# A change to a kernel

A Trainium2 kernel in raw Bass. Each change is traced through the code before it is run; then its result is given, and at the end why.

## The inputs

From the reference program:

~~~python
kernel_name = 'mk_seq_postln_d1_jaxref_r8_c23313'
_drawn_inputs = setup_inputs
def setup_inputs(seed: int=0):
    np.random.seed(seed)
    _w = jnp.asarray
    def _L0_attn_setup():
        import math
        import jax, jax.numpy as jnp
        import numpy as np
        B, C, D = (4, 256, 128)
        DQ = DV = 64
        H = 16
        key = jax.random.key(seed)
        kx, kq, kk, kv, kw = jax.random.split(key, 5)
        x = jax.random.normal(kx, (B, C, D), dtype=jnp.float32)
        Q = jax.random.normal(kq, (DQ, D, H), dtype=jnp.float32) / math.sqrt(D)
        K = jax.random.normal(kk, (DQ, D, H), dtype=jnp.float32) / math.sqrt(D)
        V = jax.random.normal(kv, (DV, D, H), dtype=jnp.float32) / math.sqrt(D)
        W = jax.random.normal(kw, (D, DV, H), dtype=jnp.float32) / math.sqrt(DV)
        return {'x': x, 'Q': Q, 'K': K, 'V': V, 'W': W}
    _L0_attn_in = _L0_attn_setup()
    def _L0_ffn_setup():
        import jax, jax.numpy as jnp
        import numpy as np
        B, T, C, H, E, K = (4, 128, 128, 512, 8, 2)
        key = jax.random.key(seed)
        ks = jax.random.split(key, 5)
        scale = 0.02
        return {'x': jax.random.normal(ks[0], (B, T, C), dtype=jnp.float32), 'Wg': jax.random.normal(ks[1], (C, E), dtype=jnp.float32) * scale, 'W1': jax.random.normal(ks[2], (E, C, H), dtype=jnp.float32) * scale, 'W3': jax.random.normal(ks[3], (E, C, H), dtype=jnp.float32) * scale, 'W2': jax.random.normal(ks[4], (E, H, C), dtype=jnp.float32) * scale}
    _L0_ffn_in = _L0_ffn_setup()
    _d = {'L0_attn_x': _L0_attn_in['x'], 'L0_attn_Q': _L0_attn_in['Q'], 'L0_attn_K': _L0_attn_in['K'], 'L0_attn_V': _L0_attn_in['V'], 'L0_attn_W': _L0_attn_in['W'], 'L0_ffn_Wg': _L0_ffn_in['Wg'], 'L0_ffn_W1': _L0_ffn_in['W1'], 'L0_ffn_W3': _L0_ffn_in['W3'], 'L0_ffn_W2': _L0_ffn_in['W2']}
    _x0 = _d['L0_attn_x']
    _d['L0_attn_x'] = jax.random.normal(jax.random.fold_in(jax.random.key(seed), 1), (32, 256, 128), dtype=_x0.dtype)
    del _x0
    return _d
def setup_inputs(seed=0):
    import zlib
    import numpy as np
    out = dict(_drawn_inputs(seed))
    spreads = {}
    factors = {'L0_attn_Q': 8.0,
     'L0_attn_K': 8.0,
     'L0_ffn_Wg': 7.786,
     'L0_ffn_W1': 6.866,
     'L0_ffn_W3': 6.826,
     'L0_ffn_W2': 6.834}
    for name, (base, spread) in spreads.items():
        noise = np.random.default_rng([zlib.crc32(name.encode()), seed]).standard_normal(out[name].shape)
        drawn = base * np.exp(spread * noise) if base else spread * noise
        out[name] = jnp.asarray(drawn.astype(out[name].dtype))
    for name, factor in factors.items():
        out[name] = (out[name] * factor).astype(out[name].dtype)
    return out
~~~

## The kernel

This version passes the check below. Parts that the changes do not touch are left out, as marked.

~~~python
from contextlib import ExitStack
import concourse.bass as bass
from concourse import mybir
F32 = mybir.dt.float32
F32R = mybir.dt.float32r
BF16 = mybir.dt.bfloat16
I32 = mybir.dt.int32
U32 = mybir.dt.uint32
ALU = mybir.AluOpType
ACT = mybir.ActivationFunctionType
AX = mybir.AxisListType
P = 128
BIG = 1.0e30
EPS = 1e-05
def wait_alone(eng, met, *waits):
    waits = [(s, c if isinstance(c, int) else eng.to_reg(c)) for s, c in waits]
    eng.wait_ge(met, 1)
    for s, c in waits:
        if not isinstance(c, int) or c > 0:
            eng.wait_ge(s, c)
def attention_phase(nc, ctx, keep, xT, x, wq, wk, wv, wz, wg, w1, w3, w2, x1_dram, slot_list):
    NB, C, D = x.shape
    N = NB * C
    E = wg.shape[1]
    F = w1.shape[2]
# ... lines 26 to 32 stand in the diff
    TRIPS = NB // 2
    SCALE = 1.0 / P
    RAW = 8
    REGION = N
    def sb(name, shape, dt=F32):
        return ctx.enter_context(nc.sbuf_tensor(name, shape, dt))
# ... lines 39 to 57 stand in the diff
    stats = [sb(f"stats{i}", [P, TC, 6]) for i in range(2)]
    mv = [sb(f"mv{i}", [P, TC, 2]) for i in range(2)]
    veps = [sb(f"veps{i}", [P, TC]) for i in range(2)]
    rstd = [sb(f"rstd{i}", [P, TC]) for i in range(2)]
    x1_cur = [sb(f"x1_cur{i}", [P, TC, D]) for i in range(2)]
    x1T_sb = sb("x1T_sb", [P, C])
    wg_sb = sb("wg_sb", [P, E])
    lg = sb("lg", [P, GROUPS // 2, E])
# ... lines 66 to 69 left out
    desc = sb("desc", [P, GROUPS // 2, E])
    desc_i = sb("desc_i", [P, GROUPS // 2, E], I32)
    onehot = sb("onehot", [P, GROUPS // 2, 2, E])
    onehot_b = sb("onehot_b", [P, GROUPS // 2, 2, E], BF16)
    gap = sb("gap", [P, GROUPS // 2])
    egap = sb("egap", [P, GROUPS // 2])
    egap1 = sb("egap1", [P, GROUPS // 2])
    place = sb("place", [P, GROUPS, E])
# ... lines 78 to 84 stand in the diff
    ones_b = sb("ones_b", [P, P], BF16)
    x1_cen = [sb(f"x1_cen{i}", [P, TC, D]) for i in range(2)]
    neghalf = sb("neghalf", [P, TC])
# ... lines 88 to 100 stand in the diff
    xt_landed = [sem(f"xt_landed{i}") for i in range(2)]
# ... lines 102 to 109 stand in the diff
    pT_done = sem("pT_done")
    pT_evac = sem("pT_evac")
    rinv_done = sem("rinv_done")
# ... lines 113 to 119 stand in the diff
    bn_done = sem("bn_done")
    stats_done = sem("stats_done")
    veps_done = sem("veps_done")
    rstd_done = sem("rstd_done")
# ... lines 124 to 130 left out
    route_step = sem("route_step")
    onehot_ready = sem("onehot_ready")
    gap_ready = sem("gap_ready")
    egap_ready = sem("egap_ready")
# ... lines 135 to 144 stand in the diff
    f_hi_done = sem("f_hi_done")
    f_ready = sem("f_ready")
    x1_stored = [sem(f"x1_stored{i}") for i in range(2)]
    block = ctx.enter_context(nc.Block())
    def wait(eng, s, count):
        if not isinstance(count, int) or count > 0:
            eng.wait_ge(s, count)
# ... lines 152 to 156 left out
    class At:
        def __init__(self, i, k, first, last):
            self.i, self.k, self.first, self.last = i, k, first, last
            self.kb, self.hp = k // NP, k % NP
        def pair(self, off):
            return self.i * (2 * NP) + (self.k + off)
        def has(self, off):
            return (not self.first or self.k + off >= 0) and (not self.last or self.k + off < 2 * NP)
        def batch(self, off):
            return self.i * 2 + (self.kb + off)
        def has_batch(self, off):
            return (not self.first or self.kb + off >= 0) and (not self.last or self.kb + off < 2)
        def u_piece(self):
            off = 1 if self.hp >= U_LAG else 0
            if self.has_batch(off) and not (self.first and self.kb + off == 0):
                return off, (self.hp - U_LAG) % UC
            return None
        def has_route(self, hp):
            return self.k % (2 * NP) == hp and not (self.first and self.k < 2 * NP)
        def trip(self):
            return self.i + (self.k // (2 * NP) - 1)
        def hp_of(self, off):
            return (self.k + off) % NP
        def par(self, off):
            return (self.k + off) % 2
        def bpar(self, off):
            return (self.kb + off) % 2
    def trips(eng, step, tail):
        for k in range(2 * NP):
            step(At(0, k, True, False))
        with eng.Fori(1, TRIPS - 1) as i:
            for k in range(2 * NP):
# ... lines 189 to 202 stand in the diff
            sp.dma_start(x_res[j][:], x[bass.ds(b, 1)].rearrange("b (t p) d -> p (b t) d", p=P)).then_inc(xr_landed[j], 16)
        def step(at):
            if at.hp != 0:
                return
            if at.has_batch(2):
                wait(sp, xt_split, at.batch(1))
                load_xT(at.batch(2), at.bpar(2))
            if at.has_batch(-1):
                wait(sp, x1_ready, at.batch(0))
                sp.dma_start(x1_dram[bass.ds(at.batch(-1), 1)].rearrange("b (t p) d -> p (b t) d", p=P),
                             x1_cur[at.bpar(-1)][:]).then_inc(x1_stored[at.bpar(-1)], 16)
            if at.has_batch(1):
                wait(sp, r_ready, at.batch(0))
# ... lines 216 to 218 left out
        sp.dma_start(wg_sb[:], wg).then_inc(wg_landed, 16)
        trips(sp, step, 1 + NP)
        for j in range(2):
            sp.wait_ge(x1_stored[j], 16 * TRIPS)
    @block.gpsimd
    def _(pool):
        nc.gpsimd.memset(ident[:], 0.0).then_inc(consts, 1)
        nc.gpsimd.memset(mask[:], 0.0).then_inc(consts, 1)
        nc.gpsimd.memset(tri[:], 1.0).then_inc(consts, 1)
        nc.gpsimd.memset(ones_b[:], 1.0).then_inc(consts, 1)
        nc.gpsimd.memset(neghalf[:], -0.5).then_inc(consts, 1)
        nc.gpsimd.memset(eps[:], EPS).then_inc(consts, 1)
        pool.wait_ge(consts, 6)
        nc.gpsimd.affine_select(out=ident[:], in_=ident[:], compare_op=ALU.not_equal, fill=1.0, base=0,
                                pattern=[[-1, P]], channel_multiplier=1).then_inc(consts, 1)
        nc.gpsimd.affine_select(out=mask[:, P:], in_=mask[:, P:], compare_op=ALU.is_ge, fill=BIG, base=0,
                                pattern=[[-1, P]], channel_multiplier=1).then_inc(consts, 1)
        nc.gpsimd.affine_select(out=tri[:], in_=tri[:], compare_op=ALU.is_gt, fill=0.0, base=0,
                                pattern=[[1, P]], channel_multiplier=-1).then_inc(consts, 1)
        rows = slot_list.shape[0] // P
        nc.gpsimd.memset(blank[:], 0).then_inc(blank_ready, 1)
# ... lines 240 to 248 stand in the diff
        def load_piece(n):
            m, e = pieces[n]
            pool.dma_start(raw_piece(n), (w1, w3)[m][e]).then_inc(f_landed[n % RAW], 16)
        def split_piece(n):
            m, e = pieces[n]
            pool.wait_ge(f_hi_done, n + 1)
            nc.gpsimd.tensor_tensor(w_lo[m][:, e], raw_piece(n), w_hi[m][:, e].bitcast(F32), ALU.subtract).then_inc(f_ready, 1)
# ... lines 256 to 273 stand in the diff
        def step(at):
# ... lines 275 to 282 stand in the diff
                return
            if at.has_batch(-1):
                j = at.bpar(-1)
                b = at.batch(-1)
                wait(pool, stats_done, b + 1)
                if not (at.first and at.kb < 3):
                    wait(pool, x1_stored[j], at.i * 16 + ((at.kb - 1) // 2) * 16)
                nc.gpsimd.tensor_tensor(veps[j][:], mv[j][:, :, 1], eps[:], ALU.add).then_inc(veps_done, 1)
                pool.wait_ge(veps_done, b + 1)
                nc.gpsimd.tensor_tensor(rstd[j][:], veps[j][:], neghalf[:], ALU.pow).then_inc(rstd_done, 1)
                pool.wait_ge(rstd_done, b + 1)
                nc.gpsimd.tensor_tensor(x1_cen[j][:], r_sb[j][:], mv[j][:, :, 0:1].to_broadcast([P, TC, D]),
                                        ALU.subtract).then_inc(cen_done, 1)
# ... lines 296 to 325 stand in the diff
            act.wait_ge(u_done, b * UC + (c + 1))
            if c == 0:
                wait(act, z_step, (b - 1) * NP)
            t, quarter = c % 2, c // 2
            nc.scalar.activation(u_sb[j][:, t, quarter * 512:quarter * 512 + 512], M[:], ACT.Copy).then_inc(u_evac, 1)
        def step(at):
            if at.has(0):
                n = at.pair(0)
                j = at.par(0)
                wait(act, pT_done, n - 1)
# ... lines 336 to 346 stand in the diff
                    act.wait_ge(f_landed[n % RAW], n // RAW * 16 + 16)
                    nc.scalar.activation(w_hi[m][:, e], raw_piece(n), ACT.Copy).then_inc(f_hi_done, 1)
            if at.hp == 4 and at.has_batch(-1):
                act.wait_ge(x1T_done, at.batch(0))
                wait(act, logits_done, at.batch(-1))
                nc.scalar.activation(x1T_sb[:], Z[at.bpar(-1)][:, 0:C], ACT.Copy).then_inc(x1T_evac, 1)
            if at.has_route(CHOOSE):
                act.wait_ge(gap_ready, at.trip() + 1)
                wait(act, entry_ready, at.trip())
                nc.scalar.activation(egap[:], gap[:], ACT.Exp).then_inc(egap_ready, 1)
            if at.hp == NP - 1 and at.has_batch(2):
                xt_high(at.batch(2), at.bpar(2), (at.i + (at.kb + 2) // 2) * 16 + 16)
            if at.u_piece():
# ... lines 360 to 388 stand in the diff
                n = at.pair(-1)
# ... lines 390 to 407 stand in the diff
                dve.wait_ge(xr_landed[j], (at.i + (at.kb - 1) // 2) * 16 + 16)
                wait(dve, x1_ready, b - 1)
                nc.vector.tensor_tensor(r_sb[j][:], Z[j][:, 0:TC * D].rearrange("p (t d) -> p t d", t=TC), x_res[j][:],
                                        ALU.add).then_inc(r_ready, 1)
                dve.wait_ge(r_ready, b + 1)
# ... lines 413 to 415 left out
                wait_alone(dve, consts, (bn_done, b + 1))
# ... lines 417 to 419 left out
            if at.hp == 5 and at.has_batch(-1):
                jt = at.bpar(-1) * TC
                dve.wait_ge(logits_done, at.batch(0))
                nc.vector.tensor_copy(lg[:, jt:jt + TC], Z[at.bpar(-1)][:, 0:TC * E].rearrange("p (t e) -> p t e", e=E)).then_inc(lg_ready, 1)
# ... lines 424 to 430 stand in the diff
            n = [0]
            def link(ins):
                n[0] += 1
                ins.then_inc(route_step, 1)
                dve.wait_ge(route_step, t * STEPS + n[0])
            def first_of(values, c):
                link(nc.vector.tensor_reduce(top[:, c], values[:], AX.X, ALU.max))
                link(nc.vector.tensor_tensor(eq[:], values[:], top[:, c].unsqueeze(2).to_broadcast([P, T4, E]), ALU.is_equal))
# ... lines 439 to 443 left out
            wait(dve, place_ready, t)
# ... lines 445 to 448 left out
            wait(dve, egap_ready, t)
            nc.vector.tensor_tensor(gap[:], top[:, 1], top[:, 0], ALU.subtract).then_inc(gap_ready, 1)
            assert n[0] == 11
        def assign(t, prefix):
            n = [11]
            def link(ins):
                n[0] += 1
                ins.then_inc(route_step, 1)
                dve.wait_ge(route_step, t * STEPS + n[0])
            counts = prefix[:, 0:(GROUPS + 1) * E].rearrange("p (g e) -> p g e", e=E)
            dve.wait_ge(prefix_done, t + 1)
            wait(dve, entry_next, t)
            link(nc.vector.tensor_tensor(place[:], counts[:, 0:GROUPS], count[:].unsqueeze(1).to_broadcast([P, GROUPS, E]), ALU.add))
            link(nc.vector.tensor_tensor(place[:], place[:], onehot[:].rearrange("p t c e -> p (t c) e"), ALU.mult))
            nc.vector.tensor_tensor(count[:], count[:], counts[:, GROUPS], ALU.add).then_inc(place_ready, 1)
            link(nc.vector.tensor_reduce(slot_f[:], place[:], AX.X, ALU.add))
            nc.vector.tensor_copy(slot_u[:], slot_f[:])
            dve.wait_ge(egap_ready, t + 1)
            link(nc.vector.tensor_scalar(egap1[:], egap[:], 1.0, None, ALU.add))
            w = entry[:].rearrange("p (t c) w -> p t c w", c=2)[:, :, :, 2].bitcast(F32)
            link(nc.vector.reciprocal(w[:, :, 0], egap1[:]))
            nc.vector.tensor_tensor(w[:, :, 1], w[:, :, 0], egap[:], ALU.mult).then_inc(entry_ready, 1)
            assert n[0] == STEPS
# ... lines 472 to 483 stand in the diff
        def project(at, off):
            n = at.pair(off)
            cols = slice(at.hp_of(off) * P, at.hp_of(off) * P + P)
# ... lines 487 to 517 stand in the diff
            j = at.par(off)
            hp = at.hp_of(off)
            b_off = (at.k + off) // NP - at.kb
            b = at.batch(b_off)
            jb = at.bpar(b_off)
            wait_u = hp % 2 == 0
            if wait_u:
                pe.wait_ge(u_evac, b * UC + (hp + 2))
            if hp == 0:
                wait(pe, r_ready, b - 1)
# ... lines 528 to 536 stand in the diff
            wait(pe, u_evac, b * UC + c)
            pe.wait_ge(xt_split, b + 1)
            t, quarter = c % 2, c // 2
            cols = slice(quarter * 512, quarter * 512 + 512)
            rows = slice(t * P, t * P + P)
            nc.tensor.matmul(M[:], xT_hi[j][:, rows], wvz_hi[:, cols], start=True, stop=False)
            nc.tensor.matmul(M[:], xT_lo[j][:, rows], wvz_hi[:, cols], start=False, stop=False)
            nc.tensor.matmul(M[:], xT_hi[j][:, rows], wvz_lo[:, cols], start=False, stop=True).then_inc(u_done, 1)
        def step(at):
            if at.has(0):
                scores(at)
            if at.has(1):
                project(at, 1)
            b, hp = at.batch(0), at.hp
# ... lines 551 to 558 stand in the diff
                last.then_inc(x1T_done, 1)
            if hp == 5 and at.has_batch(-1):
                pe.wait_ge(x1T_evac, b)
                for t in range(TC):
                    last = nc.tensor.matmul(aux[:, t * E:t * E + E], x1T_sb[:, t * P:t * P + P], wg_sb[:], start=True, stop=True)
# ... lines 564 to 571 stand in the diff
                for g in range(GROUPS):
                    last = nc.tensor.matmul(aux[:, (g + 1) * E:(GROUPS + 1) * E].rearrange("p (g e) -> p g e", e=E), ones_b[:],
                                            oh[:, g:g + 1].to_broadcast([P, GROUPS - g, E]), start=False,
                                            stop=(g == GROUPS - 1), skip_group_check=True)
                last.then_inc(prefix_done, 1)
            if at.has(-1):
                transpose_p(at, -1)
            if at.has(-2):
                values(at, -2)
            if at.u_piece():
# ... lines 582 to 595 stand in the diff
def experts_phase(nc, ctx, keep, x1, slot_list, y):
    w1_hi, w3_hi = keep["w_hi"]
    w1_lo, w3_lo = keep["w_lo"]
    w2 = keep["w2"]
    count = keep["count"]
    E, F = w1_hi.shape[1:]
    N = x1.shape[0] * x1.shape[1]
    D = x1.shape[2]
    A = F // P
    REGION = N
    RING = 8
    LAG = 6
    TILES = 2 * N // P + E
    TRIPS = TILES // RING
    assert TRIPS * RING == TILES
    def sb(name, shape, dt=F32):
        return ctx.enter_context(nc.sbuf_tensor(name, shape, dt))
    def ps(name):
        return ctx.enter_context(nc.psum_tensor(name, [P, 512], F32))
    def sem(name):
        return ctx.enter_context(nc.semaphore(name))
    ident = sb("ident2", [P, P])
# ... lines 618 to 633 left out
    entry = [sb(f"slots{i}", [P, 3], U32) for i in range(RING)]
# ... lines 635 to 644 left out
    consts = sem("consts2")
# ... lines 646 to 661 left out
    block = ctx.enter_context(nc.Block())
    def wait(eng, s, value):
        if not isinstance(value, int) or value > 0:
            eng.wait_ge(s, value)
    class At:
        def __init__(self, i, k, first, last):
            self.i, self.k, self.first, self.last = i, k, first, last
        def tile(self, off):
            return self.i * RING + (self.k + off)
        def has(self, off):
            return (not self.first or self.k + off >= 0) and (not self.last or self.k + off < RING)
        def ring(self, off, n=RING):
            return (self.k + off) % n
        def use(self, off):
            return self.i + (self.k + off) // RING
# ... lines 677 to 687 left out
    def _(sp):
        def load_slots(at, off):
            r = at.ring(off)
            wait(sp, y_stored, (at.tile(off) - RING + 1) * 16)
            row = sp.value_load(table[0:1, 0, bass.ds(at.tile(off), 1)], min_val=0, max_val=E * REGION)
            sp.dma_start(entry[r][:], slot_list[bass.ds(row, P)]).then_inc(slots_landed[r], 16)
        sp.wait_ge(table_ready, 1)
        trips(sp, lambda at: at.has(0) and load_slots(at, 0), 0)
    @block.gpsimd
    def _(pool):
        nc.gpsimd.memset(ident[:], 0.0).then_inc(consts, 1)
        pool.wait_ge(consts, 1)
        nc.gpsimd.affine_select(out=ident[:], in_=ident[:], compare_op=ALU.not_equal, fill=1.0, base=0,
                                pattern=[[-1, P]], channel_multiplier=1).then_inc(consts, 1)
        nc.gpsimd.iota(base_i[:], pattern=[[REGION, E]], base=0, channel_multiplier=0).then_inc(iotas, 1)
        nc.gpsimd.iota(slot_i[:], pattern=[[1, TILES], [0, E]], base=0, channel_multiplier=0).then_inc(iotas, 1)
        def step(at):
            if at.has(0):
                r = at.ring(0)
                wait_alone(pool, consts, (slots_landed[r], at.use(0) * 16 + 16), (xT_done, at.tile(0) - RING + 1))
                nc.gpsimd.indirect_dma_start(out=xg[r][:], out_offset=None, in_=x1.rearrange("b c d -> (b c) d"),
                                             in_offset=bass.IndirectOffsetOnAxis(ap=entry[r][:, 0:1], axis=0)
# ... lines 710 to 718 left out
    def _(act):
        def x_high(at, off):
            act.wait_ge(xT_done, at.tile(off + 1))
            wait(act, up_done, at.tile(off) - RING + 1)
            nc.scalar.activation(xg_hi[at.ring(off)][:], XT[:, 0:P], ACT.Copy).then_inc(xT_hi_done, 1)
        def step(at):
            if at.has(0):
                j = at.ring(0, 2)
                act.wait_ge(up_done, at.tile(1))
                wait(act, hid_ready, at.tile(-1))
# ... lines 729 to 731 left out
            if at.has(-2):
                act.wait_ge(down_done, at.tile(-1))
                wait(act, y_stored, (at.tile(-2) - RING + 1) * 16)
                r = at.ring(-2)
                nc.scalar.activation(y_sb[r][:], YO[:, 0:D], ACT.Copy, scale=entry[r][:, 2:3].bitcast(F32)).then_inc(y_ready, 1)
            if at.has(-1):
                j = at.ring(-1, 2)
                act.wait_ge(hidT_done, at.tile(0))
                wait(act, down_done, at.tile(-2))
# ... lines 741 to 745 left out
    def _(dve):
# ... lines 747 to 776 left out
        def step(at):
            if at.has(0):
                j = at.ring(0, 2)
                dve.wait_ge(gate_done, at.tile(1))
                wait(dve, hidT_done, at.tile(-1))
# ... lines 782 to 788 left out
    def _(pe):
        def transpose_x(at, off):
            r = at.ring(off)
            pe.wait_ge(x_gathered[r], at.use(off) * 16 + 16)
            wait(pe, xT_split, at.tile(off))
# ... lines 794 to 796 left out
        def up(at):
# ... lines 798 to 800 left out
            wait(pe, hid_ready, at.tile(-1))
# ... lines 802 to 807 left out
        def transpose_hid(at, off):
            j = at.ring(off, 2)
            pe.wait_ge(hid_ready, at.tile(off + 1))
            wait(pe, hidT_evac, at.tile(off))
# ... lines 812 to 814 left out
        def down(at, off):
# ... lines 816 to 818 left out
            wait(pe, y_ready, at.tile(off))
# ... lines 820 to 838 left out
def finish_phase(nc, ctx, x1, y, out):
    NB, C, D = x1.shape
    N = NB * C
    TB = 4
    STEPS = N // (P * TB)
    def sb(name, shape, dt=F32):
        return ctx.enter_context(nc.sbuf_tensor(name, shape, dt))
    def sem(name):
        return ctx.enter_context(nc.semaphore(name))
    R = 4
# ... lines 849 to 861 left out
    consts = sem("consts3")
    landed = [sem(f"landed{i}") for i in range(R)]
# ... lines 864 to 872 left out
    block = ctx.enter_context(nc.Block())
    def rows(a, n):
# ... lines 875 to 877 left out
    def _(sp):
        for n in range(STEPS):
            r = n % R
            if n >= R:
                sp.wait_ge(sum2, n - R + 1)
            sp.dma_start(xa[r][:], rows(xf, n)).then_inc(landed[r], 16)
            sp.dma_start(ya[r][:], rows(y, n)).then_inc(landed[r], 16)
            sp.dma_start(yb[r][:], rows(y[N:2 * N], n)).then_inc(landed[r], 16)
    @block.vector
    def _(dve):
        def shift(n):
            j = n % 2
            dve.wait_ge(rs_done, n + 1)
            nc.vector.scalar_tensor_tensor(out=nm[j][:], in0=mv[j][:, :, 0], scalar=-1.0, in1=rs[j][:], op0=ALU.mult,
                                           op1=ALU.mult).then_inc(nm_done, 1)
        for n in range(STEPS):
            r, j = n % R, n % 2
            dve.wait_ge(landed[r], n // R * 48 + 48)
            nc.vector.tensor_tensor(s1[j][:], xa[r][:], ya[r][:], ALU.add).then_inc(sum1, 1)
# ... lines 897 to 901 left out
            nc.vector.tensor_tensor(s2[j][:], s1[j][:], yb[r][:], ALU.add).then_inc(sum2, 1)
# ... lines 903 to 912 left out
    def _(pool):
        nc.gpsimd.memset(neghalf[:], -0.5).then_inc(consts, 1)
        nc.gpsimd.memset(eps[:], EPS).then_inc(consts, 1)
        pool.wait_ge(consts, 2)
        for n in range(STEPS):
            j = n % 2
            pool.wait_ge(mv_done, n + 1)
            nc.gpsimd.tensor_tensor(ve[j][:], mv[j][:, :, 1], eps[:], ALU.add).then_inc(ve_done, 1)
# ... lines 921 to 923 left out
    def _(act):
        for n in range(STEPS):
# ... lines 926 to 933 left out
            act.dma_start(rows(of, n), o[r][:]).then_inc(stored[r], 16)
        for r in range(R):
            act.wait_ge(stored[r], (STEPS - 1 - r) // R * 16 + 16)
def program(nc, xT, x, wq, wk, wv, wz, wg, w1, w3, w2, out):
    NB, C, D = x.shape
    N = NB * C
    E, _, F = w1.shape
    x1 = nc.dram_tensor("x1", [NB, C, D], F32).ap()
    slot_list = nc.dram_tensor("slot_list", [E * N + P, 3], U32).ap()
    y = nc.dram_tensor("y", [2 * N + E * N + P, D], F32).ap()
    with ExitStack() as ctx:
        def sb(name, shape, dt=F32):
            return ctx.enter_context(nc.sbuf_tensor(name, shape, dt))
# ... lines 947 to 958 left out
def kernel(**inputs):
    import numpy as _np
    import concourse.bacc as _bacc
    from concourse import mybir as _mybir
    from concourse.bass_utils import run_bass_kernel_spmd as _run
    x = _np.asarray(inputs["L0_attn_x"])
# ... lines 965 to 972 stand in the diff
        "w1": _np.asarray(inputs["L0_ffn_W1"]),
        "w3": _np.asarray(inputs["L0_ffn_W3"]),
        "w2": _np.asarray(inputs["L0_ffn_W2"]),
# ... lines 976 to 986 left out
~~~

## The check

Each version is built for the chip and then run in the instruction-level simulator with its race detector on. The run must end, and the outputs must be finite and agree with the reference within bounds. A version can fail by a data race, a semaphore race, a deadlock, NaN or inf, wrong values, a read of memory that it has not written, or a refusal by the build. The simulator fills memory that was never written with NaN and refuses most reads of bytes that still belong to an earlier tile.

## Change 1, to the kernel above

~~~diff
--- before.py
+++ after.py
@@ -26,7 +26,7 @@
     GROUPS = 2 * (C // P) * 2
     H, HD = 16, 64
     NP = H // 2
-    CHOOSE, ASSIGN, SCATTER = 7, NP + 3, NP + 4
+    CHOOSE, ASSIGN, SCATTER = NP - 2, NP, NP
     U_LAG = 2
     UC = 8
     TC = C // P
@@ -39,19 +39,19 @@
     def sem(name):
         return ctx.enter_context(nc.semaphore(name))
     w_raw = sb("w_raw", [P, 4, H * HD])
-    wq_hi, wq_lo = sb("wq_hi", [P, H * HD], F32R), sb("wq_lo", [P, H * HD], F32R)
-    wk_hi, wk_lo = sb("wk_hi", [P, H * HD], F32R), sb("wk_lo", [P, H * HD], F32R)
+    wqk_hi, wqk_lo = sb("wqk_hi", [P, H * D], F32R), sb("wqk_lo", [P, H * D], F32R)
     wvz_hi, wvz_lo = sb("wvz_hi", [P, H * D], F32R), sb("wvz_lo", [P, H * D], F32R)
     xT_raw = [sb(f"xT_raw{i}", [P, C]) for i in range(2)]
     xT_hi = [sb(f"xT_hi{i}", [P, C], F32R) for i in range(2)]
     xT_lo = [sb(f"xT_lo{i}", [P, C], F32R) for i in range(2)]
     x_res = [sb(f"x_res{i}", [P, TC, D]) for i in range(2)]
-    qk_sb = [sb(f"qk_sb{i}", [P, 2 * C]) for i in range(2)]
+    t_hi = [sb(f"t_hi{i}", [P, 2 * C], F32R) for i in range(2)]
+    t_lo = [sb(f"t_lo{i}", [P, 2 * C], F32R) for i in range(2)]
     nmax = [sb(f"nmax{i}", [P, 2, 2]) for i in range(2)]
-    p_sb = [sb(f"p_sb{i}", [P, 2, 384]) for i in range(2)]
-    pT_sb = [sb(f"pT_sb{i}", [P, 2, 384]) for i in range(2)]
+    p_sb = [sb(f"p_sb{i}", [P, 3 * C]) for i in range(2)]
+    pT_sb = [sb(f"pT_sb{i}", [P, 3 * C]) for i in range(2)]
     u_sb = [sb(f"u_sb{i}", [P, TC, H * D]) for i in range(2)]
-    wv_raw, wz_raw = (u_sb[1][0:HD, t].rearrange("v (h d) -> v h d", d=D) for t in range(2))
+    wv_raw, wz_raw, wk_raw, wq_raw = (u_sb[j][0:HD, t].rearrange("v (h d) -> v h d", d=D) for j in (1, 0) for t in range(2))
     rsum = [sb(f"rsum{i}", [P, 2, 2]) for i in range(2)]
     rinv = [sb(f"rinv{i}", [P, 2, 2]) for i in range(2)]
     r_sb = [sb(f"r_sb{i}", [P, TC, D]) for i in range(2)]
@@ -78,7 +78,7 @@
     slot_f = sb("slot_f", [P, GROUPS])
     slot_u = sb("slot_u", [P, GROUPS], U32)
     entry = sb("entry", [P, GROUPS, 3], U32)
-    entry_step = sb("entry_step", [P, GROUPS, 2], U32)
+    entry_step = sb("entry_step", [P, GROUPS, 2], I32)
     blank = sb("blank", [P, slot_list.shape[0] // P, 3], U32)
     region_i = sb("region_i", [P, E], I32)
     tri = sb("tri", [P, P], BF16)
@@ -88,13 +88,17 @@
     eps = sb("eps", [P, TC])
     ident = sb("ident", [P, P])
     mask = sb("mask", [P, 2 * P])
-    S = [ctx.enter_context(nc.psum_tensor(f"psS{i}", [P, 2, 512], F32)) for i in range(2)]
-    QK = ctx.enter_context(nc.psum_tensor("psQK", [P, 512], F32))
+    S = [ctx.enter_context(nc.psum_tensor(f"psS{i}", [P, 1024], F32)) for i in range(2)]
+    T = ctx.enter_context(nc.psum_tensor("psT", [P, 512], F32))
     Z = [ctx.enter_context(nc.psum_tensor(f"psZ{i}", [P, 512], F32)) for i in range(2)]
     M = ctx.enter_context(nc.psum_tensor("psM", [P, 512], F32))
-    WVZ = [S[n // 2][:, n % 2] for n in range(4)]
-    w_landed = sem("w_landed")
+    WQK = [S[n // 2][:, n % 2 * 512:n % 2 * 512 + 512] for n in range(4)]
+    WVZ = [T[:], Z[0][:], Z[1][:], M[:]]
+    SCORES = [[(h * C, C), (2 * C + h * P, P)] for h in range(2)]
+    BLOCKS = [[(2 * C + h * P, h * C, 0, 0), (h * C, h * C + P, 0, 1), (h * C + P, 2 * C + h * P, 1, 1)] for h in range(2)]
+    wqk_landed = sem("wqk_landed")
     wvz_landed = sem("wvz_landed")
+    wqk_done = sem("wqk_done")
     w_hi_done = sem("w_hi_done")
     w_ready = sem("w_ready")
     consts = sem("consts")
@@ -102,8 +106,9 @@
     xr_landed = [sem(f"xr_landed{i}") for i in range(2)]
     xt_hi_done = sem("xt_hi_done")
     xt_split = sem("xt_split")
-    qk_done = sem("qk_done")
-    qk_evac = sem("qk_evac")
+    t_done = sem("t_done")
+    t_hi_done = sem("t_hi_done")
+    t_split = sem("t_split")
     scores_done = sem("scores_done")
     max_done = sem("max_done")
     p_ready = sem("p_ready")
@@ -113,7 +118,6 @@
     p_scaled = sem("p_scaled")
     z_step = sem("z_step")
     wvz_done = sem("wvz_done")
-    wvz_hi_done = sem("wvz_hi_done")
     u_done = sem("u_done")
     u_evac = sem("u_evac")
     r_ready = sem("r_ready")
@@ -135,10 +139,9 @@
     prefix_done = sem("prefix_done")
     place_ready = sem("place_ready")
     entry_ready = sem("entry_ready")
-    scattered = sem("scattered")
     entry_next = sem("entry_next")
     blank_ready = sem("blank_ready")
-    blank_stored = sem("blank_stored")
+    lists_written = sem("lists_written")
     route_init = sem("route_init")
     f_landed = [sem(f"f_landed{i}") for i in range(RAW)]
     w2_landed = sem("w2_landed")
@@ -189,14 +192,14 @@
                 step(At(i, k, False, False))
         for k in range(2 * NP + tail):
             step(At(TRIPS - 1, k, False, True))
-    DRAIN = NP + 5
+    DRAIN = 2 * NP
     @block.sync
     def _(sp):
         def load_xT(b, j):
             sp.dma_start(xT_raw[j][:], xT[bass.ds(b, 1)].rearrange("b p c -> p (b c)")).then_inc(xt_landed[j], 16)
         load_xT(0, 0)
-        for n, w in enumerate((wq, wk)):
-            sp.dma_start(w_raw[:, n], w).then_inc(w_landed, 16)
+        for dst, w in ((wk_raw, wk), (wq_raw, wq)):
+            sp.dma_start(dst, w).then_inc(wqk_landed, 16)
         for dst, w in ((wv_raw, wv), (wz_raw, wz)):
             sp.dma_start(dst, w).then_inc(wvz_landed, 16)
         def load_x(b, j):
@@ -240,9 +243,10 @@
         pool.wait_ge(blank_ready, 1)
         nc.gpsimd.iota(blank[:, :, 1], pattern=[[1, rows]], base=2 * N, channel_multiplier=rows).then_inc(blank_ready, 1)
         pool.wait_ge(blank_ready, 2)
-        pool.dma_start(slot_list.rearrange("(p r) w -> p r w", r=rows), blank[:]).then_inc(blank_stored, 16)
-        nc.gpsimd.iota(entry[:, :, 0], pattern=[[P, GROUPS // 2], [0, 2]], base=0, channel_multiplier=1).then_inc(route_init, 1)
-        nc.gpsimd.iota(entry[:, :, 1], pattern=[[P, GROUPS // 2], [N, 2]], base=0, channel_multiplier=1).then_inc(route_init, 1)
+        pool.dma_start(slot_list.rearrange("(p r) w -> p r w", r=rows), blank[:]).then_inc(lists_written, 16)
+        for w, choice in ((0, 0), (1, N)):
+            nc.gpsimd.iota(entry[:, :, w].bitcast(I32), pattern=[[P, GROUPS // 2], [choice, 2]], base=-P * GROUPS // 2,
+                           channel_multiplier=1).then_inc(route_init, 1)
         nc.gpsimd.iota(entry_step[:], pattern=[[0, GROUPS * 2]], base=P * GROUPS // 2, channel_multiplier=0).then_inc(route_init, 1)
         nc.gpsimd.iota(desc_i[:], pattern=[[0, GROUPS // 2], [-1, E]], base=E, channel_multiplier=0).then_inc(route_init, 1)
         nc.gpsimd.iota(region_i[:], pattern=[[REGION, E]], base=0, channel_multiplier=0).then_inc(route_init, 1)
@@ -256,18 +260,27 @@
             if n + RAW < len(pieces):
                 pool.wait_ge(f_ready, n + 1)
                 load_piece(n + RAW)
-        def scatter(t):
-            wait_alone(pool, consts, (entry_ready, t + 1))
-            for g in range(GROUPS):
-                if g:
-                    wait_alone(pool, consts, (scattered, (t * GROUPS + g) * 16))
-                nc.gpsimd.indirect_dma_start(out=slot_list, out_offset=bass.IndirectOffsetOnAxis(ap=slot_u[:, g:g + 1], axis=0),
-                                             in_=entry[:, g], in_offset=None).then_inc(scattered, 16)
-            pool.wait_ge(scattered, (t + 1) * (GROUPS * 16))
-            nc.gpsimd.tensor_tensor(entry[:, :, 0:2], entry[:, :, 0:2], entry_step[:], ALU.add).then_inc(entry_next, 1)
+        def written(t, g):
+            return t * (GROUPS * 16) + (g + 1) * 16
+        def advance(t):
+            pool.wait_ge(lists_written, written(t, 0))
+            places = entry[:, :, 0:2].bitcast(I32)
+            nc.gpsimd.tensor_tensor(places, places, entry_step[:], ALU.add).then_inc(entry_next, 1)
+        def scatter(t, g):
+            wait_alone(pool, consts, (entry_ready, t + 1), (lists_written, written(t, g)))
+            nc.gpsimd.indirect_dma_start(out=slot_list, out_offset=bass.IndirectOffsetOnAxis(ap=slot_u[:, g:g + 1], axis=0),
+                                         in_=entry[:, g], in_offset=None).then_inc(lists_written, 16)
+        def scale(at):
+            n = at.pair(0)
+            j = at.par(0)
+            pool.wait_ge(rinv_done, n + 1)
+            for c, (o, w) in enumerate(SCORES[0]):
+                p = p_sb[j][:, o:o + 2 * w].rearrange("p (h k) -> p h k", h=2)
+                last = nc.gpsimd.tensor_tensor(p, p, rinv[j][:, :, c:c + 1].to_broadcast([P, 2, w]), ALU.mult)
+            last.then_inc(p_scaled, 1)
         def split(b, j, n_trip):
             pool.wait_ge(xt_landed[j], n_trip)
-            wait(pool, qk_done, (b - 1) * NP)
+            wait(pool, scores_done, (b - 1) * NP)
             wait(pool, u_done, (b - 1) * UC)
             pool.wait_ge(xt_hi_done, b + 1)
             nc.gpsimd.tensor_tensor(xT_lo[j][:], xT_raw[j][:], xT_hi[j][:].bitcast(F32), ALU.subtract).then_inc(xt_split, 1)
@@ -275,8 +288,12 @@
             if at.first and 2 * at.k < len(pieces):
                 for n in (2 * at.k, 2 * at.k + 1):
                     split_piece(n)
-            if at.has_route(SCATTER):
-                scatter(at.trip())
+            if at.has(0):
+                scale(at)
+            if at.has_route(CHOOSE):
+                advance(at.trip())
+            if at.k % (2 * NP) >= SCATTER and at.has_route(at.k % (2 * NP)):
+                scatter(at.trip(), at.k % (2 * NP) - SCATTER)
             if at.hp == NP - 1 and at.has_batch(2):
                 split(at.batch(2), at.bpar(2), (at.i + (at.kb + 2) // 2) * 16 + 16)
             if at.hp != 0:
@@ -296,30 +313,30 @@
                 pool.wait_ge(cen_done, b + 1)
                 nc.gpsimd.tensor_tensor(x1_cur[j][:], x1_cen[j][:], rstd[j][:].unsqueeze(2).to_broadcast([P, TC, D]),
                                         ALU.mult).then_inc(x1_ready, 1)
+        for n in range(RAW):
+            load_piece(n)
         split(0, 0, 16)
         split(1, 1, 16)
-        pool.wait_ge(w_ready, 2)
-        for n in range(RAW):
-            load_piece(n)
         for e in range(E):
             pool.dma_start(keep["w2"][:, e].rearrange("p (a c) -> p a c", c=D),
                            w2[e].rearrange("(a p) c -> p a c", p=P)).then_inc(w2_landed, 16)
-        pool.wait_ge(blank_stored, 16)
         pool.wait_ge(w2_landed, 16 * E)
         trips(pool, step, DRAIN)
+        pool.wait_ge(lists_written, written(TRIPS, 0))
     @block.scalar
     def _(act):
-        act.wait_ge(w_landed, 32)
-        for n, (hi, s) in enumerate(((wq_hi, -SCALE), (wk_hi, 1.0))):
-            nc.scalar.activation(hi[:], w_raw[:, n], ACT.Copy, scale=s).then_inc(w_hi_done, 1)
-        def qk_copy(at, off):
+        def w_high(ready, products, hi, scale):
+            act.wait_ge(ready, 1)
+            for q, product in enumerate(products):
+                nc.scalar.activation(hi[:, q * 512:q * 512 + 512], product, ACT.Copy, scale=scale).then_inc(w_hi_done, 1)
+        def t_high(at, off):
             n = at.pair(off)
-            act.wait_ge(qk_done, n + 1)
+            act.wait_ge(t_done, n + 1)
             wait(act, scores_done, n - 1)
-            nc.scalar.activation(qk_sb[at.par(off)][:], QK[:], ACT.Copy).then_inc(qk_evac, 1)
+            nc.scalar.activation(t_hi[at.par(off)][:], T[:], ACT.Copy).then_inc(t_hi_done, 1)
         def xt_high(b, j, n_trip):
             act.wait_ge(xt_landed[j], n_trip)
-            wait(act, qk_done, (b - 1) * NP)
+            wait(act, scores_done, (b - 1) * NP)
             wait(act, u_done, (b - 1) * UC)
             nc.scalar.activation(xT_hi[j][:], xT_raw[j][:], ACT.Copy).then_inc(xt_hi_done, 1)
         def u_copy(b, j, c):
@@ -336,11 +353,11 @@
                 wait(act, rinv_done, n - 1)
                 for h in range(2):
                     act.wait_ge(max_done, n * 4 + (h * 2 + 2))
-                    for c, (o, w) in enumerate(((0, 256), (256, 128))):
-                        nc.scalar.activation(p_sb[j][:, h, o:o + w], S[j][:, h, o:o + w], ACT.Exp, bias=nmax[j][:, h, c:c + 1],
+                    for c, (o, w) in enumerate(SCORES[h]):
+                        nc.scalar.activation(p_sb[j][:, o:o + w], S[j][:, o:o + w], ACT.Exp, bias=nmax[j][:, h, c:c + 1],
                                              scale=-1.0, accum_out=rsum[j][:, h, c:c + 1]).then_inc(p_ready, 1)
             if at.has(1):
-                qk_copy(at, 1)
+                t_high(at, 1)
             if at.first and 2 * at.k < len(pieces):
                 for n in (2 * at.k, 2 * at.k + 1):
                     m, e = pieces[n]
@@ -360,29 +377,35 @@
                 off, c = at.u_piece()
                 u_copy(at.batch(off), at.bpar(off), c)
         xt_high(0, 0, 16)
-        qk_copy(At(0, 0, True, False), 0)
+        w_high(wqk_done, WQK, wqk_hi, -SCALE)
+        w_high(wvz_done, WVZ, wvz_hi, 1.0 / H)
         xt_high(1, 1, 16)
-        act.wait_ge(wvz_done, 1)
-        for q in range(4):
-            cols = slice(q * 512, q * 512 + 512)
-            nc.scalar.activation(wvz_hi[:, cols], WVZ[q], ACT.Copy, scale=1.0 / H).then_inc(wvz_hi_done, 1)
+        t_high(At(0, 0, True, False), 0)
         for c in range(UC):
             u_copy(0, 0, c)
         trips(act, step, DRAIN)
     @block.vector
     def _(dve):
-        for n, (hi, lo, s) in enumerate(((wq_hi, wq_lo, -SCALE), (wk_hi, wk_lo, 1.0))):
-            dve.wait_ge(w_hi_done, n + 1)
-            nc.vector.scalar_tensor_tensor(out=lo[:], in0=w_raw[:, n], scalar=s, in1=hi[:].bitcast(F32),
-                                           op0=ALU.mult, op1=ALU.subtract).then_inc(w_ready, 1)
+        def w_low(products, hi, lo, scale, before):
+            for q, product in enumerate(products):
+                cols = slice(q * 512, q * 512 + 512)
+                dve.wait_ge(w_hi_done, before + q + 1)
+                nc.vector.scalar_tensor_tensor(out=lo[:, cols], in0=product, scalar=scale, in1=hi[:, cols].bitcast(F32),
+                                               op0=ALU.mult, op1=ALU.subtract).then_inc(w_ready, 1)
+        def t_low(at, off):
+            j = at.par(off)
+            dve.wait_ge(t_hi_done, at.pair(off + 1))
+            nc.vector.tensor_tensor(t_lo[j][:], T[:], t_hi[j][:].bitcast(F32), ALU.subtract).then_inc(t_split, 1)
+        w_low(WQK, wqk_hi, wqk_lo, -SCALE, 0)
+        w_low(WVZ, wvz_hi, wvz_lo, 1.0 / H, 4)
         def step(at):
             if at.has(0):
                 n = at.pair(0)
                 j = at.par(0)
                 wait_alone(dve, consts, (scores_done, n + 1), (p_ready, (n - 1) * 4))
                 for h in range(2):
-                    for c, (o, w) in enumerate(((0, 256), (256, 128))):
-                        s_ap = S[j][:, h, o:o + w]
+                    for c, (o, w) in enumerate(SCORES[h]):
+                        s_ap = S[j][:, o:o + w]
                         nc.vector.tensor_tensor_reduce(out=s_ap, in0=s_ap, in1=mask[:, 2 * P - w:], scale=1.0, scalar=3.0e38,
                                                        op0=ALU.add, op1=ALU.min, accum_out=nmax[j][:, h, c:c + 1]).then_inc(max_done, 1)
             if at.has(-1):
@@ -390,18 +413,15 @@
                 j = at.par(-1)
                 dve.wait_ge(pT_done, n + 1)
                 wait(dve, z_step, n - 1)
-                nc.vector.tensor_copy(pT_sb[j][:], S[j][:, :, 0:384]).then_inc(pT_evac, 1)
+                nc.vector.tensor_copy(pT_sb[j][:], S[j][:, 0:3 * C]).then_inc(pT_evac, 1)
+            if at.has(1):
+                t_low(at, 1)
             if at.has(0):
                 n = at.pair(0)
                 j = at.par(0)
                 dve.wait_ge(p_ready, n * 4 + 4)
+                wait(dve, p_scaled, n - 1)
                 nc.vector.reciprocal(rinv[j][:], rsum[j][:]).then_inc(rinv_done, 1)
-                dve.wait_ge(rinv_done, n + 1)
-                for h in range(2):
-                    for c, (o, w) in enumerate(((0, 256), (256, 128))):
-                        p = p_sb[j][:, h, o:o + w]
-                        last = nc.vector.tensor_scalar(p, p, rinv[j][:, h, c:c + 1], None, ALU.mult)
-                last.then_inc(p_scaled, 1)
             if at.hp == 2 and at.has_batch(-1):
                 b, j = at.batch(-1), at.bpar(-1)
                 dve.wait_ge(z_step, at.batch(0) * NP)
@@ -424,7 +444,7 @@
             if at.has_route(CHOOSE):
                 choose(at.trip())
             if at.has_route(ASSIGN):
-                assign(at.trip(), Z[at.bpar(-1)])
+                assign(at.trip(), Z[at.bpar(0)])
         T4 = GROUPS // 2
         STEPS = 16
         def choose(t):
@@ -472,12 +492,8 @@
         dve.wait_ge(route_init, 5)
         nc.vector.tensor_copy(desc[:], desc_i[:]).then_inc(route_init, 1)
         nc.vector.tensor_copy(count[:], region_i[:]).then_inc(route_init, 1)
-        for q in range(4):
-            cols = slice(q * 512, q * 512 + 512)
-            dve.wait_ge(wvz_hi_done, q + 1)
-            nc.vector.scalar_tensor_tensor(out=wvz_lo[:, cols], in0=WVZ[q], scalar=1.0 / H, in1=wvz_hi[:, cols].bitcast(F32),
-                                           op0=ALU.mult, op1=ALU.subtract).then_inc(w_ready, 1)
         dve.wait_ge(route_init, 7)
+        t_low(At(0, 0, True, False), 0)
         trips(dve, step, DRAIN)
     @block.tensor
     def _(pe):
@@ -487,31 +503,35 @@
             b_off = (at.k + off) // NP - at.kb
             if at.hp_of(off) == 0:
                 pe.wait_ge(xt_split, at.batch(b_off) + 1)
-            wait(pe, qk_evac, n)
+            wait(pe, t_split, n)
             j = at.bpar(b_off)
-            for o, hi, lo in ((0, wq_hi, wq_lo), (C, wk_hi, wk_lo)):
-                out = QK[:, o:o + C]
-                nc.tensor.matmul(out, hi[:, cols], xT_hi[j][:], start=True, stop=False)
-                nc.tensor.matmul(out, lo[:, cols], xT_hi[j][:], start=False, stop=False)
-                last = nc.tensor.matmul(out, hi[:, cols], xT_lo[j][:], start=False, stop=True)
-            last.then_inc(qk_done, 1)
+            for h in range(2):
+                out = T[:, h * C:h * C + C]
+                cols = slice((2 * at.hp_of(off) + h) * D, (2 * at.hp_of(off) + h + 1) * D)
+                nc.tensor.matmul(out, wqk_hi[:, cols], xT_hi[j][:], start=True, stop=False)
+                nc.tensor.matmul(out, wqk_hi[:, cols], xT_lo[j][:], start=False, stop=False)
+                last = nc.tensor.matmul(out, wqk_lo[:, cols], xT_hi[j][:], start=False, stop=True)
+            last.then_inc(t_done, 1)
         def scores(at):
             n = at.pair(0)
-            j = at.par(0)
+            j, jb = at.par(0), at.bpar(0)
             wait(pe, pT_evac, n - 1)
-            pe.wait_ge(qk_evac, n + 1)
-            for o, q0, nk in ((0, P, 2 * P), (2 * P, 0, P)):
-                for h in range(2):
-                    r = slice(h * HD, h * HD + HD)
-                    last = nc.tensor.matmul(S[j][:, h, o:o + nk], qk_sb[j][r, q0:q0 + P], qk_sb[j][r, C:C + nk], start=True, stop=True)
+            pe.wait_ge(t_split, n + 1)
+            for out, q0, nk in ((S[j][:, 0:2 * C], P, C), (S[j][:, 2 * C:3 * C], 0, P)):
+                x_hi, x_lo = (x[jb][:, q0:q0 + P] for x in (xT_hi, xT_lo))
+                hi, lo = (t[j][:].rearrange("p (h k) -> p h k", h=2)[:, :, 0:nk] for t in (t_hi, t_lo))
+                out = out.rearrange("p (h k) -> p h k", h=2)
+                nc.tensor.matmul(out, x_hi, hi, start=True, stop=False)
+                nc.tensor.matmul(out, x_hi, lo, start=False, stop=False)
+                last = nc.tensor.matmul(out, x_lo, hi, start=False, stop=True)
             last.then_inc(scores_done, 1)
         def transpose_p(at, off):
             n = at.pair(off)
             j = at.par(off)
             pe.wait_ge(p_scaled, n + 1)
             for h in range(2):
-                for c in range(3):
-                    last = nc.tensor.transpose(S[j][:, h, c * P:c * P + P], p_sb[j][:, h, c * P:c * P + P], ident[:])
+                for o, oT, _, _ in BLOCKS[h]:
+                    last = nc.tensor.transpose(S[j][:, oT:oT + P], p_sb[j][:, o:o + P], ident[:])
             last.then_inc(pT_done, 1)
         def values(at, off):
             n = at.pair(off)
@@ -528,9 +548,8 @@
             pe.wait_ge(pT_evac, n + 1)
             for h in range(2):
                 cols = slice((2 * hp + h) * D, (2 * hp + h + 1) * D)
-                for t, block, tu in ((0, 2, 0), (1, 0, 0), (1, 1, 1)):
-                    last = nc.tensor.matmul(Z[jb][:, t * D:t * D + D], pT_sb[j][:, h, block * P:block * P + P],
-                                            u_sb[jb][:, tu, cols], start=(hp == 0 and h == 0 and t == 0),
+                for _, oT, tk, t in BLOCKS[h]:
+                    last = nc.tensor.matmul(Z[jb][:, t * D:t * D + D], pT_sb[j][:, oT:oT + P], u_sb[jb][:, tk, cols], start=(hp == 0 and h == 0 and t == 0),
                                             stop=(hp == NP - 1 and h == 1), skip_group_check=True)
             last.then_inc(z_step, 1)
         def u_chunk(b, j, c):
@@ -551,8 +570,6 @@
             aux = Z[at.bpar(-1)]
             if hp == 4 and at.has_batch(-1):
                 pe.wait_ge(x1_ready, b)
-                if at.kb % 2 == 1 and not at.first:
-                    pe.wait_ge(place_ready, at.trip() + 1)
                 j = at.bpar(-1)
                 for t in range(TC):
                     last = nc.tensor.transpose(aux[:, t * P:t * P + P], x1_cur[j][:, t], ident[:])
@@ -564,8 +581,7 @@
                 last.then_inc(logits_done, 1)
             if at.has_route(ASSIGN):
                 pe.wait_ge(onehot_ready, at.trip() + 1)
-                if at.has_batch(-1):
-                    pe.wait_ge(r_ready, b)
+                aux = Z[at.bpar(0)]
                 oh = onehot_b[:].rearrange("p t c e -> p (t c) e")
                 nc.tensor.matmul(aux[:, 0:GROUPS * E], tri[:], oh.rearrange("p g e -> p (g e)"), start=True, stop=False,
                                  skip_group_check=True)
@@ -582,14 +598,15 @@
                 off, c = at.u_piece()
                 u_chunk(at.batch(off), at.bpar(off), c)
         pe.wait_ge(consts, 9)
-        pe.wait_ge(wvz_landed, 32)
-        for h in range(H):
-            last = nc.tensor.matmul(WVZ[h // 4][:, h % 4 * D:h % 4 * D + D], wv_raw[:, h], wz_raw[:, h], start=True, stop=True)
-        last.then_inc(wvz_done, 1)
-        pe.wait_ge(w_ready, 2)
+        for landed, done, products, left, right in ((wqk_landed, wqk_done, WQK, wk_raw, wq_raw),
+                                                    (wvz_landed, wvz_done, WVZ, wv_raw, wz_raw)):
+            pe.wait_ge(landed, 32)
+            for h in range(H):
+                last = nc.tensor.matmul(products[h // 4][:, h % 4 * D:h % 4 * D + D], left[:, h], right[:, h], start=True, stop=True)
+            last.then_inc(done, 1)
         pe.wait_ge(wg_landed, 16)
+        pe.wait_ge(w_ready, 8)
         project(At(0, 0, True, False), 0)
-        pe.wait_ge(w_ready, 6)
         for c in range(UC):
             u_chunk(0, 0, c)
         trips(pe, step, DRAIN)
@@ -965,8 +982,8 @@
     lay = {
         "xT": x.transpose(0, 2, 1),
         "x": x,
-        "wq": _np.asarray(inputs["L0_attn_Q"]).transpose(1, 2, 0).reshape(128, 1024),
-        "wk": _np.asarray(inputs["L0_attn_K"]).transpose(1, 2, 0).reshape(128, 1024),
+        "wq": _np.asarray(inputs["L0_attn_Q"]).transpose(0, 2, 1),
+        "wk": _np.asarray(inputs["L0_attn_K"]).transpose(0, 2, 1),
         "wv": _np.asarray(inputs["L0_attn_V"]).transpose(0, 2, 1),
         "wz": _np.asarray(inputs["L0_attn_W"]).transpose(1, 2, 0),
         "wg": _np.asarray(inputs["L0_ffn_Wg"]),
~~~

### Trace

1. The diff, in order.
   - Route constants become CHOOSE 6, ASSIGN 8, SCATTER 8 (NP = 8).
   - Wq/Wk become one product, `wqk_hi/lo`. `qk_sb` becomes `t_hi/t_lo`. `p_sb`, `pT_sb` and `S` become flat with new column offsets. `wk_raw`/`wq_raw` alias `u_sb[0]`.
   - `entry_step` becomes I32. QK becomes T. WQK uses the S banks and WVZ uses T, Z and M.
   - Semaphores `wqk_*`, `t_*` and `lists_written` are new. DRAIN becomes 16.
   - SP loads the new weights.
   - Pool: `entry` starts one trip low, `advance` and per-group `scatter` replace the old scatter, and Pool takes over `scale`.
   - ACT gets `w_high` and `t_high`. DVE gets `w_low` and `t_low` and loses the scaling.
   - PE gets new `project`, `scores`, `BLOCKS` and prefix bank, and loses two waits. The host layout of wq and wk changes.

2. Do the PSUM tensors fit? S takes 2 x 2 banks, T one, Z two, M one: eight. The `scores` output is 2 x 256 columns in bank 0 of S and 2 x 128 in bank 1, each within one bank.

3. Is the algebra kept? `wk_raw` as left and `wq_raw` as right give [dk, dq]. `project` then gives T[dq, key], and `scores` contracts dq with x. The `(0, 2, 1)` transposes give [64, 16, 128], which matches `v h d`. The blocks for h=0 go 512→0, 0→128, 128→512, and for h=1 640→256, 256→384, 384→640. Destinations are disjoint and the key and query tiles are right.

4. Who writes the aliases first? DMAs write `wk_raw` and `wq_raw`, and PE waits `wqk_landed` 32. ACT overwrites `u_sb[0]` only after `w_high` has waited `wqk_done` and `wvz_done`. That closes it.

5. Is the prefix bank safe? ASSIGN at k=8 uses Z[1], whose logits were copied at k=5, before `onehot_ready`. The next writer is `values` of pair 8 at PE step 10, behind `pT_evac`; DVE makes that copy in step 9, after `assign` in step 8. The removed `place_ready` wait is covered.

6. Route counts: `written(0, 0)` = 16, the blank DMA. `scatter(t, g)` waits for exactly the earlier scatters. Entry starts at -512 and `advance(0)` makes it 0. In the tail, k=24..31 gives g=0..7, so DRAIN 16 covers all groups.

7. Does `assign(t)` still follow the scatters of t-1? It keeps `wait(dve, entry_next, t)`, yet `advance(t-1)` now supplies that count before those scatters are issued. In a middle trip DVE's wait for `pT_done` of the previous pair reaches Pool's later `scale`, which follows `advance(t)`, so it is ordered. In the last tail no `scale` runs. `assign(15)` at k=24 then has no printed wait behind completion of `scatter(14, 7)`, which reads `entry[:, 7]`. This is a possible race, very late in the run.

8. Is a bank shared by two engines? ACT starts Exp for h=0 at `max_done` n*4+2, reading S columns 0:256, while DVE may rewrite columns 256:512 for h=1. Both are in bank 0; before, each head had its own bank. The Trainium skill's PSUM page says ScalarE and VectorE accesses to one bank and quadrant at once collide even at disjoint columns. Nothing orders the two. Whether this is reported depends on timing and on what the detector tracks.

9. Does moving the scaling to Pool close a cycle? Pool's `step` runs `scale(at)` and then, at hp 0, the normalisation block with `wait(pool, stats_done, b + 1)`. The guard `if at.hp != 0:` followed by `return` is unchanged.
   - Pool k=0: `scale` of pair 0; no batch -1.
   - Pool k=8: `scale` of pair 8 raises `p_scaled` to 9. The block then runs with b=0 and waits `stats_done` >= 1.
   - Pool k=9, which scales pair 9 and raises `p_scaled` to 10, comes only after that wait.

10. When does DVE raise `stats_done` to 1? The statistics block is guarded by `if at.hp == 2 and at.has_batch(-1)`, so for b=0 it is in DVE step 10. The `bn_done` wait stands in that block, with the aggregate in its left-out lines.
   - DVE step 9 needs `pT_done` 9, hence `p_scaled` 9, which is available.
   - DVE step 10 meets `if at.has(-1)` before the statistics: n=9, `dve.wait_ge(pT_done, n + 1)`, so 10.

11. Who raises `pT_done` to 10? `transpose_p(at, -1)` in PE step 10, for pair 9, after `pe.wait_ge(p_scaled, n + 1)` = 10. Only Pool's `scale` increments `p_scaled`, and the tenth is in Pool step 9. The chain is: Pool at step 8 waits for DVE's step-10 statistics; DVE at step 10 waits for PE's transpose of pair 9; PE waits for Pool's step 9.

12. Can anything pass around it? `stats_done` has no initial credit and no other visible producer. The `z_step` count of 8 is reached in PE step 9, but DVE is in order and stands at the earlier `pT_done` wait. Before the change DVE scaled `p_sb` itself, so Pool could sit at hp 0 until step 10 harmlessly; that independence is what the change removes. The other new waits look acyclic: `t_low(k+1)` needs ACT's `t_high(k+1)`, which needs `project(k+1)` from the same PE step.

13. Ranking: the Pool, DVE and PE cycle at pair 9 of the first trip is met on every schedule. The tail race of step 7 is never reached. The shared bank of step 8 comes earlier in time but depends on overlap and on the detector. The forecast is that the run stops with Pool on `stats_done`, DVE on `pT_done` and PE on `p_scaled`.

Verdict before the run: it deadlocks (chance of passing: 3 in 100).

### Result

The version failed with a data race.

~~~text
PsumBankConflict: PSUM bank conflict (core 0): Activation READ(psS0) and the earlier DVE WRITE(psS0) both use PSUM bank 0, partitions 0-31, and nothing orders them: the earlier instruction is DVE instruction #16 and engine Activation is only synchronized with DVE instructions through #15.
Prior Instruction I-1611 : DVE TENSOR_TENSOR_REDUCE_ADD_MIN out=[dt.float32@psS0_set+256:[[1024, 128], [1, 256]], dt.float32@nmax0_set+2:[[4, 128], [1, 1]]] in=[dt.float32@psS0_set+256:[[1024, 128], [1, 256]], dt.float32@mask_set:[[256, 128], [1, 256]], 300000000000000000000000000000000000000, 1] isa_opcode=174 verify=True op_name=TENSOR_TENSOR_REDUCE_ADD_MIN rd1_en=True subdim=0 shape=CustomDveShape.TTSS imm2=0.0 row=1 perf_max=0 stateful=False 
Current Instruction I-711 : ACT Activation wait:S[max_done]>=2 out=[dt.float32@p_sb0_set:[[768, 128], [1, 256]], dt.float32@rsum0_set:[[4, 128], [1, 1]]] in=[dt.float32@psS0_set:[[1024, 128], [1, 256]], dt.float32@nmax0_set:[[4, 128], [1, 1]], -1, 0] func=ActivationFunctionType.Exp  update:S[p_ready]++1
~~~

## Trying a fix

Step 8 found this fault: Activation I-711, released at `max_done` 2, reads `psS0` columns 0:256 while DVE I-1611 writes 256:512. Steps 9 to 12 hold too, so Pool must normalise in step 10, at `hp` 2. Step 7's tail race needs `entry_next` at t+1.

~~~diff
--- before.py
+++ after.py
@@ -297,5 +297,5 @@
             if at.hp == NP - 1 and at.has_batch(2):
                 split(at.batch(2), at.bpar(2), (at.i + (at.kb + 2) // 2) * 16 + 16)
-            if at.hp != 0:
+            if at.hp != 2:
                 return
             if at.has_batch(-1):
@@ -353,5 +353,5 @@
                 wait(act, rinv_done, n - 1)
                 for h in range(2):
-                    act.wait_ge(max_done, n * 4 + (h * 2 + 2))
+                    act.wait_ge(max_done, n * 4 + 4)
                     for c, (o, w) in enumerate(SCORES[h]):
                         nc.scalar.activation(p_sb[j][:, o:o + w], S[j][:, o:o + w], ACT.Exp, bias=nmax[j][:, h, c:c + 1],
@@ -478,5 +478,5 @@
             counts = prefix[:, 0:(GROUPS + 1) * E].rearrange("p (g e) -> p g e", e=E)
             dve.wait_ge(prefix_done, t + 1)
-            wait(dve, entry_next, t)
+            dve.wait_ge(entry_next, t + 1)
             link(nc.vector.tensor_tensor(place[:], counts[:, 0:GROUPS], count[:].unsqueeze(1).to_broadcast([P, GROUPS, E]), ALU.add))
             link(nc.vector.tensor_tensor(place[:], place[:], onehot[:].rearrange("p t c e -> p (t c) e"), ALU.mult))
~~~

With `max_done` at n*4+4, DVE has finished both banks of S before any Exp reads them. Pool's step 10 first scales pair 10, and DVE's statistics of that step need only `p_scaled` 10 from Pool step 9, so the cycle is gone. `advance(t)` stands in Pool step 6, ahead of `assign(t)` in DVE step 8, and follows the scatters of t-1. The new product layout has never run to the end, so wrong values or a left-out ordering remain possible. Chance of passing: 77 in 100.

The patched version passed the check.

The run bears out the three edits together, simulated only and not on a chip; no run tested an edit alone. The patch cures the bank conflict, giving up the overlap of head 0's Exp with DVE's pass over head 1. Three writes finish bank 0, so count 4 orders more than needed for head 0's first Exp only: its second Exp reads bank 1, which the fourth write finishes. "Pool must normalise in step 10" is too strong: after `scale(9)` in step 9, at `hp` 1, `p_scaled` is already 10.

## Why change 1 failed

The deciding rule is stated by the message and by the Trainium skill's PSUM page: ScalarE and VectorE may not be in one bank and quadrant at once, disjoint columns included. Before the change `S` was `[P, 2, 512]`, so each head had its own bank.

By that page a chip would be harmed whenever the two overlap: error 1004, with the colliding reads mostly wrong. ACT only reads `psS0` here, and the page says that a write colliding only with a read landed intact.

The trace in hindsight. Step 8 found the exact pair, columns and wait, and step 13 then ranked it below the deadlock because it "depends on overlap and on the detector". That was assumed. The check names a race detector, and `act.wait_ge(max_done, n * 4 + (h * 2 + 2))` leaves the third write unordered on every schedule. The fault sits in pair 0, while the cycle of steps 9 to 12 needs pair 9, so by the trace's own numbers the race is met first. Step 13's "met on every schedule" holds for both faults.

The deadlock itself holds on a recount, but no run showed it. The patched version does not have it: with the guard at `if at.hp != 2:`, Pool passes step 9 before it waits on `stats_done`.

The tail race of step 7 was not shown by a run either, and is also absent from the patched version. `dve.wait_ge(entry_next, t + 1)` puts `assign(t)` behind `advance(t)`, whose wait `written(t, 0)` covers the blank store and all scatters of earlier trips.

To carry over. When a PSUM tensor is laid out anew, list the bank and quadrants of every read and write in issue order, and check that a wait on a partial count leaves no later access by another engine unordered in the bank and quadrant about to be read or written. Rank such an unordered pair by the first step in which it occurs, not by whether the accesses would overlap in time.
